# Adjacency-masked attention layer with MLP, layer norms and a final residual norm

A Trainium2 kernel in Tile, and a series of changes to it. Each change is traced through the code, then its result is given.

The fast path walks 1024 `items`, one per frame, 512-query chunk, half of the heads and block of 128 keys. TensorE makes the scores, VectorE adds the mask, ScalarE takes `Exp`, and TensorE accumulates values in PSUM, while GpSimd adds and accumulating DMAs build the softmax sums. Apart from frame 0's projections and the first chunk's mask, which run before the walk, projections, mask turning, denominators and tails are generators in `fill`. `advance` runs them at every step with `mb != 0`, handing out one or two PSUM banks and letting one holder at a time use the `turned` buffer. Tile orders the engines and gives a tile its slot at its first write; after the fast path, the range of the row sums decides whether `general_path` recomputes everything with a row maximum.

## The reference

~~~python
import numpy as np
import jax
import jax.numpy as jnp
def _softmax(x, axis=-1):
    return jax.nn.softmax(x, axis=axis)
def _gelu(x):
    return jax.nn.gelu(x, approximate=True)
def _silu(x):
    return jax.nn.silu(x)
def _sigmoid(x):
    return jax.nn.sigmoid(x)
def _layernorm(x, axis=-1, eps=1e-5):
    m = jnp.mean(x, axis=axis, keepdims=True)
    v = jnp.var(x, axis=axis, keepdims=True)
    return (x - m) / jnp.sqrt(v + eps)
def _scatter_add(tgt, idx, src, axis=0):
    return tgt.at[idx].add(src)
def _segment_sum(src, seg, n):
    return jax.ops.segment_sum(src, seg, n)
kernel_name = 'mk_adj_resnorm_d1_adj_256_054488'
def setup_inputs(seed: int = 0):
    np.random.seed(seed)
    _w = jnp.asarray
    def _rec_inputs():
        import jax
        import jax.numpy as jnp
        _gk = jax.random.key(seed)
        x = -7.109e-05 + 0.9999 * jax.random.normal(jax.random.fold_in(_gk, 1), (8, 2048, 256), jnp.float32)
        _a = jax.random.bernoulli(jax.random.fold_in(_gk, 2), 0.00390625, (2048, 2048))
        _a = jnp.logical_or(_a, jnp.swapaxes(_a, -1, -2))
        _a = jnp.logical_or(_a, jnp.eye(2048, dtype=bool))
        adj = _a.astype(jnp.int32)
        return x, adj
    x, adj = _rec_inputs()
    def _L0_gnn_setup():
        import jax, jax.numpy as jnp
        import numpy as np
        EPS = 1e-05
        def _layernorm(x, g, b):
            mu = jnp.mean(x, axis=-1, keepdims=True)
            var = jnp.mean(jnp.square(x - mu), axis=-1, keepdims=True)
            return (x - mu) * jax.lax.rsqrt(var + EPS) * g + b
        key = jax.random.key(seed)
        ks = jax.random.split(key, 8)
        F, N, C, H = (4096, 64, 256, 8)
        x = jax.random.normal(ks[0], (F, N, C), dtype=jnp.float32)
        adj = jax.random.randint(ks[1], (N, N), 0, 2, dtype=jnp.int32)
        adj = jnp.maximum(adj, jnp.eye(N, dtype=jnp.int32))
        s = 1.0 / np.sqrt(C)
        w_qkv = jax.random.normal(ks[2], (C, 3 * C), dtype=jnp.float32) * s
        w1 = jax.random.normal(ks[3], (C, C), dtype=jnp.float32) * s
        b1 = jnp.zeros((C,), dtype=jnp.float32)
        w2 = jax.random.normal(ks[4], (C, C), dtype=jnp.float32) * s
        b2 = jnp.zeros((C,), dtype=jnp.float32)
        ln1_g = jnp.ones((C,), jnp.float32)
        ln1_b = jnp.zeros((C,), jnp.float32)
        ln2_g = jnp.ones((C,), jnp.float32)
        ln2_b = jnp.zeros((C,), jnp.float32)
        return {'x': x, 'adj': adj, 'w_qkv': w_qkv, 'ln1_g': ln1_g, 'ln1_b': ln1_b, 'ln2_g': ln2_g, 'ln2_b': ln2_b, 'w1': w1, 'b1': b1, 'w2': w2, 'b2': b2}
    _L0_gnn_all = _L0_gnn_setup()
    _L0_gnn_in = {k: v for k, v in _L0_gnn_all.items() if k in ('w_qkv', 'ln1_g', 'ln1_b', 'ln2_g', 'ln2_b', 'w1', 'b1', 'w2', 'b2', )}
    del _L0_gnn_all
    return {
        "x": x,
        "adj": adj,
        "L0_gnn_w_qkv": _L0_gnn_in["w_qkv"],
        "L0_gnn_ln1_g": _L0_gnn_in["ln1_g"],
        "L0_gnn_ln1_b": _L0_gnn_in["ln1_b"],
        "L0_gnn_ln2_g": _L0_gnn_in["ln2_g"],
        "L0_gnn_ln2_b": _L0_gnn_in["ln2_b"],
        "L0_gnn_w1": _L0_gnn_in["w1"],
        "L0_gnn_b1": _L0_gnn_in["b1"],
        "L0_gnn_w2": _L0_gnn_in["w2"],
        "L0_gnn_b2": _L0_gnn_in["b2"],
    }
def reference(x, adj, L0_gnn_w_qkv, L0_gnn_ln1_g, L0_gnn_ln1_b, L0_gnn_ln2_g, L0_gnn_ln2_b, L0_gnn_w1, L0_gnn_b1, L0_gnn_w2, L0_gnn_b2):
    import jax
    import jax.numpy as jnp
    def _L0_gnn_ref(x, adj, w_qkv, ln1_g, ln1_b, ln2_g, ln2_b, w1, b1, w2, b2):
        import jax, jax.numpy as jnp
        import numpy as np
        EPS = 1e-05
        def _layernorm(x, g, b):
            mu = jnp.mean(x, axis=-1, keepdims=True)
            var = jnp.mean(jnp.square(x - mu), axis=-1, keepdims=True)
            return (x - mu) * jax.lax.rsqrt(var + EPS) * g + b
        F, N, C = x.shape
        H = 8
        D = C // H
        qkv = jnp.einsum('fnc,ck->fnk', x, w_qkv)
        q, k, v = jnp.split(qkv, 3, axis=-1)
        q = q.reshape(F, N, H, D)
        k = k.reshape(F, N, H, D)
        v = v.reshape(F, N, H, D)
        scores = jnp.einsum('fnhd,fmhd->fhnm', q, k) / jnp.sqrt(jnp.asarray(D, x.dtype))
        mask = (adj > 0)[None, None, :, :]
        scores = jnp.where(mask, scores, jnp.asarray(-1000000000.0, x.dtype))
        attn = jax.nn.softmax(scores, axis=-1)
        t = jnp.einsum('fhnm,fmhd->fnhd', attn, v).reshape(F, N, C)
        x = _layernorm(x + t, ln1_g, ln1_b)
        h = jax.nn.relu(jnp.einsum('fnc,cd->fnd', x, w1) + b1)
        f_out = jnp.einsum('fnd,dc->fnc', h, w2) + b2
        x = _layernorm(x + f_out, ln2_g, ln2_b)
        return x
    x = _layernorm(x + _L0_gnn_ref(x, adj, L0_gnn_w_qkv, L0_gnn_ln1_g, L0_gnn_ln1_b, L0_gnn_ln2_g, L0_gnn_ln2_b, L0_gnn_w1, L0_gnn_b1, L0_gnn_w2, L0_gnn_b2), axis=-1)
    return x
~~~

## The kernel

This version passes the check below.

~~~python
import math
from collections import deque
from contextlib import ExitStack
import concourse.bass as bass
import concourse.tile as tile
from concourse import mybir
from concourse._compat import with_exitstack
from concourse.masks import make_identity
F32 = mybir.dt.float32
BF16 = mybir.dt.bfloat16
I32 = mybir.dt.int32
F8 = mybir.dt.float8e5
AF = mybir.ActivationFunctionType
ALU = mybir.AluOpType
AX = mybir.AxisListType
P = 128
H = 8
D = 32
CH = 512
EPS = 1e-5
SUM_MIN = 1e-25
SUM_MAX = 1e19
BANK, TURNED = -1, -2
MASKED = -57344.0
BIG = 2.0 ** 64
LOWEST = -3.0e38
def stats(nc, small, t, mhalf):
    st = small.tile([P, nc.vector.BN_STATS_DIM], F32, name="st")
    nc.vector.bn_stats(st, t)
    mv = small.tile([P, nc.vector.BN_AGGR_DIM], F32, name="mv")
    nc.vector.bn_aggr(mv, st)
    rs = small.tile([P, 1], F32, name="rs")
    nc.gpsimd.tensor_scalar(rs, mv[:, 1:2], EPS, 1.0, op0=ALU.add, op1=ALU.mult)
    nc.gpsimd.tensor_tensor(rs, rs, mhalf, ALU.pow)
    return mv, rs
def normalize(nc, dst, t, mv, rs):
    nc.vector.tensor_scalar(dst, t, mv[:, 0:1], rs, op0=ALU.subtract, op1=ALU.mult)
@with_exitstack
def fast_path(ctx, tc, cst, x, adj, out, RS):
    nc = tc.nc
    F, N, C = x.shape
    NCK, TPC, MB = N // CH, CH // P, N // P
    dp = ctx.enter_context(tc.tile_pool(name="dp", bufs=1, space=bass.MemoryType.DRAM))
    mkp = ctx.enter_context(tc.tile_pool(name="mkp", bufs=2))
    ld = ctx.enter_context(tc.tile_pool(name="ld", bufs=3))
    kp = ctx.enter_context(tc.tile_pool(name="kp", bufs=2 * NCK + 2))
    qp = ctx.enter_context(tc.tile_pool(name="qp", bufs=NCK + 1))
    vp = ctx.enter_context(tc.tile_pool(name="vp", bufs=2 * NCK + 2))
    pp = ctx.enter_context(tc.tile_pool(name="pp", bufs=10))
    work = ctx.enter_context(tc.tile_pool(name="work", bufs=1))
    yp = ctx.enter_context(tc.tile_pool(name="yp", bufs=2))
    op = ctx.enter_context(tc.tile_pool(name="op", bufs=1))
    small = ctx.enter_context(tc.tile_pool(name="small", bufs=4))
    ps_s = [ctx.enter_context(tc.tile_pool(name=f"ps_s{i}", bufs=1, space=bass.MemoryType.PSUM)) for i in range(3)]
    ps_x = [ctx.enter_context(tc.tile_pool(name=f"ps_x{i}", bufs=1, space=bass.MemoryType.PSUM)) for i in range(2)]
    ctx.enter_context(tc.manual_schedule())
    ident, identb, wqkv, w1s, w2s = cst["ident"], cst["identb"], cst["wqkv"], cst["w1s"], cst["w2s"]
    state = {"pair": 0, "side": None, "turn": 0, "turned": False}
    def score_pair():
        i = state["pair"]
        state["pair"] = (i + 1) % 3
        return ps_s[i].tile([P, 2, CH], F32, name=f"s{i}")
    def bank(dt=F32):
        shape = [P, CH] if dt == F32 else [P, 2, CH]
        if state["side"] is not None:
            i = 1 - state["side"]
            return ps_x[i].tile(shape, dt, name=f"x{i}")
        i = state["turn"]
        state["turn"] = (i + 1) % 5
        pool = ps_s[i] if i < 3 else ps_x[i - 3]
        return pool.tile(shape, dt, name=f"s{i}" if i < 3 else f"x{i - 3}")
    MD = dp.tile([NCK, P, MB, CH], F8, name="md")
    MK = {}
    def turn_mask(qc, mc):
        if mc == 0:
            MK[0, qc] = mkp.tile([P, MB, CH], F8, name="mask")
        cv = ld.tile([P, TPC, CH], BF16, name="in")
        for half in range(2):
            t = ld.tile([P, 2, CH], I32, name="in")
            q0 = qc * CH + half * 2 * P
            nc.sync.dma_start(t, adj[q0:q0 + 2 * P, mc * CH:(mc + 1) * CH].rearrange("(j p) m -> p j m", p=P))
            nc.vector.tensor_scalar(cv[:, 2 * half:2 * half + 2, :], t, 0.0, MASKED, op0=ALU.is_le, op1=ALU.mult)
            yield 1
        yield 1
        for half in range(2):
            yield BANK
            ps = bank(BF16)
            for r in range(2):
                for j in range(TPC):
                    rr = 2 * half + r
                    nc.tensor.transpose(ps[:, r, j * P:(j + 1) * P], cv[:, j, rr * P:(rr + 1) * P], identb)
            nc.scalar.copy(MK[0, qc][:, mc * TPC + 2 * half:mc * TPC + 2 * half + 2, :], ps, saturate=False)
        if mc == NCK - 1:
            nc.sync.dma_start(MD[qc], MK[0, qc])
    def load_mask(f, qc):
        MK[f, qc] = mkp.tile([P, MB, CH], F8, name="mask")
        nc.sync.dma_start(MK[f, qc], MD[qc])
    QT, KT, V = {}, {}, {}
    def project(f, c):
        xc = ld.tile([P, TPC, C], F32, name="in")
        nc.sync.dma_start(xc, x[f, c * CH:(c + 1) * CH, :].rearrange("(j p) c -> p j c", p=P))
        yield 3
        yield TURNED
        state["turned"] = True
        xT = work.tile([P, 2, CH], F32, name="turned")
        for a in range(2):
            yield BANK
            ps = bank()
            for j in range(TPC):
                nc.tensor.transpose(ps[:, j * P:(j + 1) * P], xc[:, j, a * P:(a + 1) * P], ident)
            nc.scalar.copy(xT[:, a, :], ps)
        yield 1
        for store, pool, name, k0 in ((KT, kp, "kT", C), (QT, qp, "qT", 0)):
            if store is QT:
                QT[f, c] = pool.tile([P, 2, CH], F32, name=name)
            for g in range(2):
                if store is KT:
                    KT[f, c, g] = pool.tile([P, CH], F32, name=name)
                yield BANK
                ps = bank()
                for a in range(2):
                    nc.tensor.matmul(ps, wqkv[:, a, k0 + g * P:k0 + (g + 1) * P], xT[:, a, :],
                                     start=(a == 0), stop=(a == 1))
                nc.scalar.copy(KT[f, c, g] if store is KT else QT[f, c][:, g, :], ps)
        for g in range(2):
            yield BANK
            v = vp.tile([P, TPC, P], F32, name="v")
            ps = bank()
            for j in range(TPC):
                for a in range(2):
                    nc.tensor.matmul(ps[:, j * P:(j + 1) * P], xT[:, a, j * P:(j + 1) * P],
                                     wqkv[:, a, 2 * C + g * P:2 * C + (g + 1) * P], start=(a == 0), stop=(a == 1))
            nc.scalar.copy(v, ps.rearrange("p (j c) -> p j c", c=P))
            V[f, c, g] = v
        state["turned"] = False
    PT, O, OT, RC = {}, {}, {}, {}
    def scores(item):
        f, qc, g, mb = item
        pt = PT[item] = pp.tile([P, 4, CH], F32, name="p")
        ps2 = [score_pair() for _ in range(2)]
        for half in (1, 0):
            for j in range(2):
                r = D * (2 * half + j)
                nc.tensor.matmul(ps2[half][:, j, :], KT[f, mb // TPC, g][r:r + D, (mb % TPC) * P:(mb % TPC + 1) * P],
                                 QT[f, qc][r:r + D, g, :], start=True, stop=True)
        for half, ps in enumerate(ps2):
            nc.vector.tensor_tensor(pt[:, 2 * half:2 * half + 2, :], ps,
                                    MK[f, qc][:, mb, None, :].to_broadcast([P, 2, CH]), ALU.add)
        nc.scalar.activation(pt, pt, AF.Exp, scale=1.0 / math.sqrt(D))
    LAST = MB - 1
    def values(item):
        f, qc, g, mb = item
        grp = (f, qc, g)
        if mb == 0:
            i = state["side"]
            O[grp] = ps_x[i].tile([P, CH], F32, name=f"x{i}")
        for h in range(4):
            r = D * h
            nc.tensor.matmul(O[grp][r:r + D, :], V[f, mb // TPC, g][:, mb % TPC, r:r + D], PT[item][:, h, :],
                             start=(mb == 0), stop=(mb == LAST))
        if mb == LAST:
            OT[grp] = op.tile([P, CH], F32, name=f"oT{g}")
            nc.scalar.copy(OT[grp], O.pop(grp))
    POOLED = (0, 3, 5, 8, 10, 12, 14)
    MOVED = ((1, 4, 7, 11), (2, 6, 9, 13))
    SUM = 4
    def add_up(item):
        f, qc, g, mb = item
        for chain in MOVED:
            if mb in chain[1:]:
                nc.gpsimd.dma_start(PT[f, qc, g, chain[0]], PT.pop(item), accum_op=ALU.add)
        if mb in POOLED[1:]:
            first = PT[f, qc, g, POOLED[0]]
            nc.gpsimd.tensor_tensor(first, first, PT.pop(item), ALU.add)
    def norm(t):
        mv = small.tile([P, TPC, nc.vector.BN_AGGR_DIM], F32, name="mv")
        for j in range(TPC):
            st = small.tile([P, nc.vector.BN_STATS_DIM], F32, name="st")
            nc.vector.bn_stats(st, t[:, j, :])
            nc.vector.bn_aggr(mv[:, j, :], st)
            if j % 2:
                yield 1
        rs = small.tile([P, TPC], F32, name="rs")
        nc.gpsimd.tensor_scalar(rs, mv[:, :, 1], EPS, 1.0, op0=ALU.add, op1=ALU.mult)
        nc.gpsimd.tensor_tensor(rs, rs, cst["mhalf"], ALU.pow)
        nb = small.tile([P, TPC], F32, name="nb")
        nc.gpsimd.tensor_tensor(nb, mv[:, :, 0], rs, ALU.mult)
        nc.gpsimd.tensor_scalar(nb, nb, -1.0, 1.0, op0=ALU.mult, op1=ALU.mult)
        yield 2
        for j in range(TPC):
            nc.scalar.activation(t[:, j, :], t[:, j, :], AF.Identity, bias=nb[:, j:j + 1], scale=rs[:, j:j + 1])
        yield 1
    def rows(v):
        return v[:, None, :].to_broadcast([P, TPC, C])
    def denominator(f, qc, g):
        grp = (f, qc, g)
        terms = [PT.pop((f, qc, g, LAST))] + [PT.pop((f, qc, g, chain[0])) for chain in MOVED + (POOLED,)]
        yield BANK
        ps = bank()
        for n, term in enumerate(terms):
            for h in range(4):
                r = D * h
                nc.tensor.matmul(ps[r:r + D, :], cst["ones"], term[:, h, :], start=(n == 0), stop=(n == 3))
        dT = op.tile([P, CH], F32, name="dT")
        nc.scalar.copy(dT, ps)
        yield 1
        yield BANK
        ps = bank()
        for j in range(TPC):
            nc.tensor.transpose(ps[:, j * P:(j + 1) * P], dT[:, j * P:(j + 1) * P], ident)
        if g == 0:
            RC[f, qc] = op.tile([P, TPC, H], F32, name="rc")
        rc = RC[f, qc]
        den = ps.rearrange("p (j c) -> p j c", c=P)[:, :, ::D]
        nc.vector.reciprocal(rc[:, :, 4 * g:4 * g + 4], den)
        nc.vector.tensor_tensor(RS[:, 0], RS[:, 0], den, ALU.add)
        nc.vector.tensor_tensor(RS[:, 1], RS[:, 1], den, ALU.min)
        if g == 1:
            start(items.index((f, qc, g, LAST)) + SUM + 2, tail(f, qc), urgent=True)
    def tail(f, qc):
        rc = RC.pop((f, qc))
        xin = x[f, qc * CH:(qc + 1) * CH, :].rearrange("(j p) c -> p j c", p=P)
        y = yp.tile([P, TPC, C], F32, name="y")
        for gg in range(2):
            oT = OT.pop((f, qc, gg))
            yield BANK
            ps = bank()
            for j in range(TPC):
                nc.tensor.transpose(ps[:, j * P:(j + 1) * P], oT[:, j * P:(j + 1) * P], ident)
            nc.vector.tensor_tensor(y[:, :, gg * P:(gg + 1) * P].rearrange("p j (h d) -> p j h d", d=D),
                                    ps.rearrange("p (j h d) -> p j h d", h=4, d=D),
                                    rc[:, :, 4 * gg:4 * gg + 4, None].to_broadcast([P, TPC, 4, D]), ALU.mult)
        yield 1
        nc.gpsimd.dma_start(y, xin, accum_op=ALU.add)
        yield 5
        yield from norm(y)
        yield TURNED
        state["turned"] = True
        yT = work.tile([P, 2, CH], F32, name="turned")
        for a in range(2):
            yield BANK
            ps = bank()
            for j in range(TPC):
                nc.tensor.transpose(ps[:, j * P:(j + 1) * P], y[:, j, a * P:(a + 1) * P], ident)
            nc.scalar.activation(yT[:, a, :], ps, AF.Identity, bias=cst["be1c"][:, a:a + 1], scale=cst["g1c"][:, a:a + 1])
        yield 1
        nc.gpsimd.tensor_tensor(y, y, rows(cst["g1r"]), ALU.mult)
        nc.gpsimd.tensor_tensor(y, y, rows(cst["be1b2r"]), ALU.add)
        hT = work.tile([P, 2, CH], F32, name="hT")
        for d in range(2):
            yield BANK
            ps = bank()
            for a in range(2):
                nc.tensor.matmul(ps, w1s[:, a, d * P:(d + 1) * P], yT[:, a, :], start=(a == 0), stop=(a == 1))
            nc.scalar.activation(hT[:, d, :], ps, AF.Relu, bias=cst["b1s"][:, d:d + 1], scale=1.0)
        state["turned"] = False
        yield 1
        z = y
        for jj in range(0, TPC, 2):
            yield BANK
            ps = bank()
            for j in range(jj, jj + 2):
                for d in range(2):
                    nc.tensor.matmul(ps[:, (j - jj) * C:(j - jj + 1) * C], hT[:, d, j * P:(j + 1) * P], w2s[:, d, :],
                                     start=(d == 0), stop=(d == 1))
            nc.vector.tensor_tensor(z[:, jj:jj + 2, :], ps.rearrange("p (b c) -> p b c", c=C), z[:, jj:jj + 2, :], ALU.add)
        yield 1
        yield from norm(z)
        nc.gpsimd.tensor_tensor(z, z, rows(cst["g2r"]), ALU.mult)
        nc.gpsimd.tensor_tensor(z, z, rows(cst["be2r"]), ALU.add)
        nc.gpsimd.dma_start(z, xin, accum_op=ALU.add)
        yield 7
        yield from norm(z)
        nc.sync.dma_start(out[f, qc * CH:(qc + 1) * CH, :].rearrange("(j p) c -> p j c", p=P), z)
    fill = []
    def start(t, gen, urgent=False):
        fill.insert(0 if urgent else len(fill), [t, gen, 1])
    def advance(t, banks):
        for e in list(fill):
            while e[0] <= t:
                if e[2] == BANK:
                    if not banks:
                        break
                    banks -= 1
                elif e[2] == TURNED and state["turned"]:
                    break
                e[2] = next(e[1], None)
                if e[2] is None:
                    fill.remove(e)
                    break
                if e[2] > 0:
                    e[0] = t + e[2]
    def mask_ahead(qc):
        for mc in range(NCK):
            yield from turn_mask(qc, mc)
    items = [(f, qc, g, mb) for f in range(F) for qc in range(NCK) for g in range(2) for mb in range(MB)]
    LEAD = 2
    AHEAD = [(NCK - 2, 0, MB // 2), (NCK - 1, 0, MB // 2), (NCK - 1, 1, 0), (NCK - 1, 1, MB // 2)]
    for c in range(NCK):
        for _ in project(0, c):
            pass
        for _ in turn_mask(0, c):
            pass
    state["side"] = 0
    for k in range(LEAD):
        scores(items[k])
    for t, (f, qc, g, mb) in enumerate(items):
        if mb == 0 and t:
            state["side"] = 1 - state["side"]
        if f == 0 and g == 0 and mb == 0 and qc + 1 < NCK:
            start(t, mask_ahead(qc + 1))
        if g == 1 and mb == 0 and (f or qc == NCK - 1) and (f + 1 < F or qc + 1 < NCK):
            load_mask(f + (qc + 1) // NCK, (qc + 1) % NCK)
        if f + 1 < F and (qc, g, mb) in AHEAD:
            start(t, project(f + 1, AHEAD.index((qc, g, mb))))
        if mb:
            hurry = (g, qc) == (1, NCK - 1) or (f and g == qc == 0 and mb < MB // 2)
            advance(t, 2 if hurry and mb % 2 else 1)
        if t + LEAD < len(items):
            nf, _, ng, nmb = items[t + LEAD]
            t0 = t
            while (nf, nmb // TPC, 1) not in V:
                advance(t0, 1)
                t0 += 1
            scores(items[t + LEAD])
        values(items[t])
        add_up(items[t])
        if mb == LAST:
            start(t + SUM, denominator(f, qc, g), urgent=True)
    t = len(items)
    while fill:
        t += 1
        advance(t, 1)
@with_exitstack
def general_path(ctx, tc, cst, x, adj, out):
    nc = tc.nc
    F, N, C = x.shape
    NT, NCK, TPC = N // P, N // CH, CH // P
    keep = ctx.enter_context(tc.tile_pool(name="gkeep", bufs=1))
    wk = ctx.enter_context(tc.tile_pool(name="gwork", bufs=1))
    small = ctx.enter_context(tc.tile_pool(name="gsmall", bufs=2))
    psp = ctx.enter_context(tc.tile_pool(name="gps", bufs=2, space=bass.MemoryType.PSUM))
    ident = cst["ident"]
    wqkv, w1s, w2s = cst["wqkv"], cst["w1s"], cst["w2s"]
    qsel = keep.tile([P, 2], F32, name="qsel")
    for i in range(4):
        for par in range(2):
            nc.gpsimd.memset(qsel[i * D:(i + 1) * D, par:par + 1], 1.0 / math.sqrt(D) / BIG if i % 2 == par else 0.0)
    KT = keep.tile([P, 2, N], F32, name="gk")
    QT = keep.tile([P, 2, N], F32, name="gq")
    V = keep.tile([P, NT, C], F32, name="gv")
    with tc.For_i(0, F, 1) as f:
        for c in range(NCK):
            xc = wk.tile([P, TPC, C], F32, name="gx")
            nc.sync.dma_start(xc, x[bass.ds(f, 1), c * CH:(c + 1) * CH, :].rearrange("o (j p) c -> p (o j) c", p=P))
            xT = wk.tile([P, 2, CH], F32, name="gxT")
            ps = psp.tile([P, 2, CH], F32, name="g")
            for a in range(2):
                for j in range(TPC):
                    nc.tensor.transpose(ps[:, a, j * P:(j + 1) * P], xc[:, j, a * P:(a + 1) * P], ident)
            nc.scalar.copy(xT, ps)
            for dst, k0 in ((KT, C), (QT, 0)):
                ps = psp.tile([P, 2, CH], F32, name="g")
                for g in range(2):
                    for a in range(2):
                        nc.tensor.matmul(ps[:, g, :], wqkv[:, a, k0 + g * P:k0 + (g + 1) * P], xT[:, a, :],
                                         start=(a == 0), stop=(a == 1))
                nc.scalar.copy(dst[:, :, c * CH:(c + 1) * CH], ps)
            ps = psp.tile([P, 2, CH], F32, name="g")
            psv = ps.rearrange("p a (b c) -> p (a b) c", c=C)
            for j in range(TPC):
                for a in range(2):
                    nc.tensor.matmul(psv[:, j, :], xT[:, a, j * P:(j + 1) * P], wqkv[:, a, 2 * C:],
                                     start=(a == 0), stop=(a == 1))
            nc.scalar.copy(V[:, c * TPC:(c + 1) * TPC, :], psv)
        with tc.For_i(0, N, P) as n0:
            xs = wk.tile([P, C], F32, name="gxs")
            nc.sync.dma_start(xs, x[bass.ds(f, 1), bass.ds(n0, P), :].rearrange("o p c -> p (o c)"))
            ai = wk.tile([P, N], I32, name="gai")
            nc.sync.dma_start(ai, adj[bass.ds(n0, P), :])
            adjs = wk.tile([P, N], F32, name="gadj")
            nc.vector.tensor_scalar(adjs, ai, 0.0, -1.0, op0=ALU.is_le, op1=ALU.mult)
            q = wk.tile([P, 2, P], F32, name="gqn")
            nc.vector.tensor_copy(q, QT[:, :, bass.ds(n0, P)])
            qz = wk.tile([P, 2, 2, P], F32, name="gqz")
            for par in range(2):
                nc.vector.tensor_scalar(qz[:, :, par, :], q, qsel[:, par:par + 1], None, op0=ALU.mult)
            y = wk.tile([P, C], F32, name="gy")
            for h in range(H):
                g, i = divmod(h, 4)
                j, par = divmod(i, 2)
                sm = wk.tile([P, N], F32, name="gsm")
                mx = small.tile([P, NCK], F32, name="gmx")
                for mc in range(NCK):
                    ps = psp.tile([P, CH], F32, name="g")
                    nc.tensor.matmul(ps, qz[64 * j:64 * j + 64, g, par, :],
                                     KT[64 * j:64 * j + 64, g, mc * CH:(mc + 1) * CH], start=True, stop=True)
                    nc.vector.tensor_tensor_reduce(
                        out=sm[:, mc * CH:(mc + 1) * CH], in0=ps, in1=adjs[:, mc * CH:(mc + 1) * CH], scale=BIG,
                        scalar=LOWEST, op0=ALU.add, op1=ALU.max, accum_out=mx[:, mc:mc + 1])
                nb = small.tile([P, 1], F32, name="gnb")
                nc.vector.tensor_reduce(nb, mx, AX.X, ALU.max, negate=True)
                sums = small.tile([P, 1], F32, name="gsum")
                nc.scalar.activation(sm, sm, AF.Exp, bias=nb, scale=1.0, accum_out=sums)
                rsum = small.tile([P, 1], F32, name="grs")
                nc.vector.reciprocal(rsum, sums)
                o = psp.tile([P, D], F32, name="go")
                for mc in range(NCK):
                    pt = psp.tile([P, TPC, P], F32, name="g")
                    for r in range(TPC):
                        nc.tensor.transpose(pt[:, r, :], sm[:, mc * CH + r * P:mc * CH + (r + 1) * P], ident)
                    pts = wk.tile([P, TPC, P], F32, name="gpt")
                    nc.scalar.copy(pts, pt)
                    for r in range(TPC):
                        m = mc * TPC + r
                        nc.tensor.matmul(o, pts[:, r, :], V[:, m, h * D:(h + 1) * D], start=(m == 0), stop=(m == NT - 1))
                nc.vector.tensor_scalar(y[:, h * D:(h + 1) * D], o, rsum, None, op0=ALU.mult)
            nc.vector.tensor_tensor(y, y, xs, ALU.add)
            mv, rs = stats(nc, small, y, cst["mhalf"][:, 0:1])
            normalize(nc, y, y, mv, rs)
            nc.vector.tensor_tensor(y, y, cst["g1r"], ALU.mult)
            nc.vector.tensor_tensor(y, y, cst["be1r"], ALU.add)
            py = psp.tile([P, 2, P], F32, name="g")
            for a in range(2):
                nc.tensor.transpose(py[:, a, :], y[:, a * P:(a + 1) * P], ident)
            yT = wk.tile([P, 2, P], F32, name="gyT")
            nc.scalar.copy(yT, py)
            ph = psp.tile([P, 2, P], F32, name="g")
            for d in range(2):
                for a in range(2):
                    nc.tensor.matmul(ph[:, d, :], w1s[:, a, d * P:(d + 1) * P], yT[:, a, :], start=(a == 0), stop=(a == 1))
            hT = wk.tile([P, 2, P], F32, name="ghT")
            for d in range(2):
                nc.scalar.activation(hT[:, d, :], ph[:, d, :], AF.Relu, bias=cst["b1s"][:, d:d + 1], scale=1.0)
            pf = psp.tile([P, C], F32, name="g")
            for d in range(2):
                nc.tensor.matmul(pf, hT[:, d, :], w2s[:, d, :], start=(d == 0), stop=(d == 1))
            z = wk.tile([P, C], F32, name="gz")
            nc.vector.tensor_tensor(z, pf, y, ALU.add)
            nc.vector.tensor_tensor(z, z, cst["b2r"], ALU.add)
            mv, rs = stats(nc, small, z, cst["mhalf"][:, 0:1])
            normalize(nc, z, z, mv, rs)
            nc.vector.tensor_tensor(z, z, cst["g2r"], ALU.mult)
            nc.vector.tensor_tensor(z, z, cst["be2r"], ALU.add)
            nc.vector.tensor_tensor(z, z, xs, ALU.add)
            mv, rs = stats(nc, small, z, cst["mhalf"][:, 0:1])
            normalize(nc, z, z, mv, rs)
            nc.sync.dma_start(out[bass.ds(f, 1), bass.ds(n0, P), :].rearrange("o p c -> p (o c)"), z)
@with_exitstack
def kernel_body(
    ctx: ExitStack,
    tc: tile.TileContext,
    x: bass.AP,
    adj: bass.AP,
    w_qkv: bass.AP,
    ln1_g: bass.AP,
    ln1_b: bass.AP,
    ln2_g: bass.AP,
    ln2_b: bass.AP,
    w1: bass.AP,
    b1: bass.AP,
    w2: bass.AP,
    b2: bass.AP,
    out: bass.AP,
):
    nc = tc.nc
    F, N, C = x.shape
    assert C == H * D == 2 * P and N % CH == 0
    NCK, TPC = N // CH, CH // P
    const = ctx.enter_context(tc.tile_pool(name="const", bufs=1))
    cst = {}
    def weight(name, src):
        t = cst[name] = const.tile([P, 2, src.shape[1]], F32, name=name)
        nc.scalar.dma_start(t, src.rearrange("(a p) k -> p a k", p=P))
    def row_of(pool, name, v):
        t = cst[name] = pool.tile([P, C], F32, name=name)
        nc.scalar.dma_start(t, bass.AP(tensor=v.tensor, offset=v.offset, ap=[[0, P], [1, C]]))
    def cols_of(name, v):
        t = cst[name] = const.tile([P, 2], F32, name=name)
        nc.scalar.dma_start(t, v.rearrange("(a p) -> p a", p=P))
    weight("wqkv", w_qkv)
    weight("w1s", w1)
    weight("w2s", w2)
    cols_of("b1s", b1)
    cols_of("g1c", ln1_g)
    cols_of("be1c", ln1_b)
    for name, v in (("g1r", ln1_g), ("g2r", ln2_g), ("be2r", ln2_b), ("be1b2r", ln1_b)):
        row_of(const, name, v)
    with tc.tile_pool(name="tmp", bufs=1) as tmp:
        row_of(tmp, "b2r", b2)
        nc.gpsimd.tensor_tensor(cst["be1b2r"], cst["be1b2r"], cst.pop("b2r"), ALU.add)
    cst["ident"] = const.tile([P, P], F32, name="ident")
    make_identity(nc, cst["ident"])
    cst["identb"] = const.tile([P, P], BF16, name="identb")
    nc.vector.tensor_copy(cst["identb"], cst["ident"])
    cst["ones"] = const.tile([P, D], F32, name="ones")
    nc.gpsimd.memset(cst["ones"], 1.0)
    cst["mhalf"] = const.tile([P, TPC], F32, name="mhalf")
    nc.gpsimd.memset(cst["mhalf"], -0.5)
    RS = const.tile([P, 2, TPC, H // 2], F32, name="RS")
    nc.gpsimd.memset(RS[:, 0], 0.0)
    nc.gpsimd.memset(RS[:, 1], 1.0)
    fast_path(tc, cst, x, adj, out, RS)
    with tc.tile_pool(name="gd", bufs=1) as gd, \
            tc.tile_pool(name="gdp", bufs=1, space=bass.MemoryType.PSUM) as gdp:
        ok = gd.tile([P, 2], F32, name="ok")
        nc.vector.tensor_reduce(ok[:, 0:1], RS[:, 0].rearrange("p a b -> p (a b)"), AX.X, ALU.add)
        nc.vector.tensor_reduce(ok[:, 1:2], RS[:, 1].rearrange("p a b -> p (a b)"), AX.X, ALU.min)
        nc.vector.tensor_scalar(ok[:, 0:1], ok[:, 0:1], SUM_MAX, None, op0=ALU.is_le)
        nc.vector.tensor_scalar(ok[:, 1:2], ok[:, 1:2], SUM_MIN, None, op0=ALU.is_ge)
        ps = gdp.tile([2, 1], F32, name="okp")
        nc.tensor.matmul(ps, ok, cst["ones"][:, 0:1], start=True, stop=True)
        n_ok = gd.tile([2, 1], F32, name="nok")
        nc.vector.tensor_copy(n_ok, ps)
        ps1 = gdp.tile([1, 1], F32, name="okq")
        nc.tensor.matmul(ps1, n_ok, cst["ones"][0:2, 0:1], start=True, stop=True)
        bad = gd.tile([1, 1], I32, name="bad")
        nc.vector.tensor_scalar(bad, ps1, 2.0 * P, None, op0=ALU.is_lt)
        flag = nc.values_load(bad[0:1, 0:1], min_val=0, max_val=1)
    with tc.If(flag > 0):
        with tc.tile_pool(name="grow", bufs=1) as grow:
            row_of(grow, "be1r", ln1_b)
            row_of(grow, "b2r", b2)
            general_path(tc, cst, x, adj, out)
_PRE = "L0_gnn_"
_INS = ["x", "adj"] + [_PRE + n for n in ("w_qkv", "ln1_g", "ln1_b", "ln2_g", "ln2_b", "w1", "b1", "w2", "b2")]
_OUTS = [((8, 2048, 256), "float32")]
def kernel(**inputs):
    import numpy as _np
    import concourse.bacc as _bacc
    import concourse.tile as _tile
    from concourse import mybir as _mybir
    from concourse.bass_utils import run_bass_kernel_spmd as _run
    nc = _bacc.Bacc("TRN2", target_bir_lowering=False, num_devices=1)
    arrays, args = {}, []
    for name in _INS:
        a = _np.ascontiguousarray(inputs[name])
        arrays[f"in_{name}_dram"] = a
        args.append(nc.dram_tensor(f"in_{name}_dram", a.shape, _mybir.dt.from_np(a.dtype), kind="ExternalInput").ap())
    for i, (shape, dtype) in enumerate(_OUTS):
        dt = _mybir.dt.from_np(_np.dtype(dtype))
        args.append(nc.dram_tensor(f"out_{i}_dram", shape, dt, kind="ExternalOutput").ap())
    with _tile.TileContext(nc) as tc:
        kernel_body(tc, *args)
    r = _run(nc, [arrays], core_ids=[0])
    return r.results[0]["out_0_dram"]
~~~

## The check

Each version is built for the chip and then run in the instruction-level simulator with its race detector on. The run must end, and the outputs must be finite and agree with the reference within bounds. A version can fail by a data race (a PSUM bank conflict among them), a semaphore race, a deadlock, NaN or inf, wrong values, a read of memory that it has not written, or a refusal by the build. The simulator fills memory that was never written with NaN and refuses most reads of bytes that still belong to an earlier tile. Tile gives a tile its slot at its first write; tiles of one tag take their slots in the order in which the code first writes them, while other ready work may be reordered; a deadlock over slots is found when the kernel is built.

## Change 1, to the kernel above

~~~diff
--- before.py
+++ after.py
@@ -20,7 +20,7 @@
 EPS = 1e-5
 SUM_MIN = 1e-25
 SUM_MAX = 1e19
-BANK, TURNED = -1, -2
+BANK, TURNED, ROOM, INPUTS = -1, -2, -3, -10
 MASKED = -57344.0
 BIG = 2.0 ** 64
 LOWEST = -3.0e38
@@ -40,11 +40,12 @@
     nc = tc.nc
     F, N, C = x.shape
     NCK, TPC, MB = N // CH, CH // P, N // P
+    LD = 3
     dp = ctx.enter_context(tc.tile_pool(name="dp", bufs=1, space=bass.MemoryType.DRAM))
     mkp = ctx.enter_context(tc.tile_pool(name="mkp", bufs=2))
-    ld = ctx.enter_context(tc.tile_pool(name="ld", bufs=3))
+    ld = ctx.enter_context(tc.tile_pool(name="ld", bufs=LD))
     kp = ctx.enter_context(tc.tile_pool(name="kp", bufs=2 * NCK + 2))
-    qp = ctx.enter_context(tc.tile_pool(name="qp", bufs=NCK + 1))
+    qp = ctx.enter_context(tc.tile_pool(name="qp", bufs=2 * NCK + 2))
     vp = ctx.enter_context(tc.tile_pool(name="vp", bufs=2 * NCK + 2))
     pp = ctx.enter_context(tc.tile_pool(name="pp", bufs=10))
     work = ctx.enter_context(tc.tile_pool(name="work", bufs=1))
~~~

The change raises the qp pool from NCK + 1 to 2 * NCK + 2 buffers, names the ld buffer count LD, and defines the constants ROOM and INPUTS. Two things are to be checked: whether qp's larger reservation fits in each SBUF partition beside pp, kp, vp and the other open pools, and whether every value that a generator yields keeps its meaning in advance.

Pools take their space in the order of the `ctx.enter_context` lines, on top of `const`. That pool holds about 15.1 KiB per partition: `wqkv` 6 KiB, `w1s` and `w2s` 4 KiB, four rows 4 KiB, then the identities, `ones`, `RS` and the small columns. Next come `mkp` with 2 x 8 = 16 KiB, `ld` 3 x 4 = 12, `kp` 10 x 2 = 20, `qp` now 10 x 4 = 40, `vp` 10 x 2 = 20 and `pp` 10 x 8 = 80. The sum is 203.1 KiB.

The Trainium skill's SBUF page leaves about 208 KiB per partition after the descriptor scratch, so less than 5 KiB remains. `work` opens next with two `[P, 2, CH]` F32 tags, `turned` and `hT`, of 4 KiB each. Its 8 KiB do not fit.

At the second place, no generator yields `ROOM` or `INPUTS`, `BANK` and `TURNED` keep -1 and -2, and `LD` is still 3. The build stops at the `work` pool.

Verdict: the build refuses it.

Result: the version was refused by the build.

~~~text
ValueError: Not enough space for pool "work" with 8 kb per partition, max_allocated=0 in MemoryType.SB. There was 4.71875 kb per partition left
  Pool allocated at kernel.py:51
  line 545, in kernel: kernel_body(tc, *args)
~~~

## Change 2, to the kernel above

~~~diff
--- before.py
+++ after.py
@@ -161,8 +161,9 @@
         if mb == LAST:
             OT[grp] = op.tile([P, CH], F32, name=f"oT{g}")
             nc.scalar.copy(OT[grp], O.pop(grp))
-    POOLED = (0, 3, 5, 8, 10, 12, 14)
-    MOVED = ((1, 4, 7, 11), (2, 6, 9, 13))
+    POOLED = (0, 3, 6, 8, 11, 13, 15)
+    MOVED = ((1, 4, 7, 10), (2, 5, 9, 12))
+    ALONE = 14
     SUM = 4
     def add_up(item):
         f, qc, g, mb = item
@@ -178,8 +179,7 @@
             st = small.tile([P, nc.vector.BN_STATS_DIM], F32, name="st")
             nc.vector.bn_stats(st, t[:, j, :])
             nc.vector.bn_aggr(mv[:, j, :], st)
-            if j % 2:
-                yield 1
+            yield 1
         rs = small.tile([P, TPC], F32, name="rs")
         nc.gpsimd.tensor_scalar(rs, mv[:, :, 1], EPS, 1.0, op0=ALU.add, op1=ALU.mult)
         nc.gpsimd.tensor_tensor(rs, rs, cst["mhalf"], ALU.pow)
@@ -189,12 +189,12 @@
         yield 2
         for j in range(TPC):
             nc.scalar.activation(t[:, j, :], t[:, j, :], AF.Identity, bias=nb[:, j:j + 1], scale=rs[:, j:j + 1])
-        yield 1
+            yield 1
     def rows(v):
         return v[:, None, :].to_broadcast([P, TPC, C])
     def denominator(f, qc, g):
         grp = (f, qc, g)
-        terms = [PT.pop((f, qc, g, LAST))] + [PT.pop((f, qc, g, chain[0])) for chain in MOVED + (POOLED,)]
+        terms = [PT.pop((f, qc, g, ALONE))] + [PT.pop((f, qc, g, chain[0])) for chain in MOVED + (POOLED,)]
         yield BANK
         ps = bank()
         for n, term in enumerate(terms):
@@ -207,7 +207,7 @@
         yield BANK
         ps = bank()
         for j in range(TPC):
-            nc.tensor.transpose(ps[:, j * P:(j + 1) * P], dT[:, j * P:(j + 1) * P], ident)
+            nc.tensor.transpose(ps[:, j * P:(j + 1) * P], dT[:, j::TPC], ident)
         if g == 0:
             RC[f, qc] = op.tile([P, TPC, H], F32, name="rc")
         rc = RC[f, qc]
@@ -219,14 +219,14 @@
             start(items.index((f, qc, g, LAST)) + SUM + 2, tail(f, qc), urgent=True)
     def tail(f, qc):
         rc = RC.pop((f, qc))
-        xin = x[f, qc * CH:(qc + 1) * CH, :].rearrange("(j p) c -> p j c", p=P)
+        xin = x[f, qc * CH:(qc + 1) * CH, :].rearrange("(p j) c -> p j c", p=P)
         y = yp.tile([P, TPC, C], F32, name="y")
         for gg in range(2):
             oT = OT.pop((f, qc, gg))
             yield BANK
             ps = bank()
             for j in range(TPC):
-                nc.tensor.transpose(ps[:, j * P:(j + 1) * P], oT[:, j * P:(j + 1) * P], ident)
+                nc.tensor.transpose(ps[:, j * P:(j + 1) * P], oT[:, j::TPC], ident)
             nc.vector.tensor_tensor(y[:, :, gg * P:(gg + 1) * P].rearrange("p j (h d) -> p j h d", d=D),
                                     ps.rearrange("p (j h d) -> p j h d", h=4, d=D),
                                     rc[:, :, 4 * gg:4 * gg + 4, None].to_broadcast([P, TPC, 4, D]), ALU.mult)
@@ -245,6 +245,7 @@
             nc.scalar.activation(yT[:, a, :], ps, AF.Identity, bias=cst["be1c"][:, a:a + 1], scale=cst["g1c"][:, a:a + 1])
         yield 1
         nc.gpsimd.tensor_tensor(y, y, rows(cst["g1r"]), ALU.mult)
+        yield 1
         nc.gpsimd.tensor_tensor(y, y, rows(cst["be1b2r"]), ALU.add)
         hT = work.tile([P, 2, CH], F32, name="hT")
         for d in range(2):
@@ -267,11 +268,13 @@
         yield 1
         yield from norm(z)
         nc.gpsimd.tensor_tensor(z, z, rows(cst["g2r"]), ALU.mult)
+        yield 1
         nc.gpsimd.tensor_tensor(z, z, rows(cst["be2r"]), ALU.add)
+        yield 1
         nc.gpsimd.dma_start(z, xin, accum_op=ALU.add)
         yield 7
         yield from norm(z)
-        nc.sync.dma_start(out[f, qc * CH:(qc + 1) * CH, :].rearrange("(j p) c -> p j c", p=P), z)
+        nc.sync.dma_start(out[f, qc * CH:(qc + 1) * CH, :].rearrange("(p j) c -> p j c", p=P), z)
     fill = []
     def start(t, gen, urgent=False):
         fill.insert(0 if urgent else len(fill), [t, gen, 1])
~~~

The change regroups the softmax partial sums, interleaves the tail's query rows by TPC, and adds yields to norm and tail. Two things are to be checked: whether a newer tail, inserted at the front of fill, writes y and hT only after the earlier users of those slots have issued their last reads, and whether dT, oT, xin and out share one row order.

A step is an index of `items`. `norm` now takes ten steps. `tail(0, 1)` first writes `y` at step 69, waits at `TURNED` from 87 to 91 for `project(1, 0)`, and enters its third `norm` at 124: `rs` at 129, activations at 131 to 134, store at 135. `tail(0, 2)` holds the other `yp` slot from 101. `hT` is clear, last read at 127.

Group (0, 3, 1) ends at 127, its denominator takes banks at 131 and 132, and `fill.insert(0 if urgent else len(fill), [t, gen, 1])` puts `tail(0, 3)` in front, to run from 133. Its first `tensor_tensor` into `y` finds both slots held and stalls VectorE. Its second `ps = bank()` needs `x1`, whose one slot that `tensor_tensor` must release, so TensorE stalls. The following `scores` cannot feed its `Exp`; behind that `Exp`, in ScalarE's FIFO, sits the last activation of `tail(0, 1)`, which its store needs. `tail(0, 2)` needs `bn_stats` on stalled VectorE.

Rows agree: query `4p + j` in `dT`, `oT`, `xin` and `out`. The circle stays closed.

Verdict: it deadlocks.

Result: the version deadlocked.

~~~text
DeadlockException: Deadlock detected!
Tile x1_3570 (needed by I-3571, InstMatmult from kernel.py::229) is waiting for a slot of tag 'x1' (without tag= or offset=, a tile's tag is its name) of pool 'ps_x1' (bufs=1); all of that tag's slots are held by x1_3564.
Tile y_3563 (needed by I-3569, InstTensorTensor from kernel.py::230) is waiting for a slot of tag 'y' (without tag= or offset=, a tile's tag is its name) of pool 'yp' (bufs=2); all of that tag's slots are held by y_1962, y_2751.
If the tiles on a line above must be live at the same time, raise bufs= for their tag or give some of them another tag.
  line 546, in kernel: with _tile.TileContext(nc) as tc:
~~~

## Change 3, to the kernel above

~~~diff
--- before.py
+++ after.py
@@ -189,7 +189,7 @@
         yield 2
         for j in range(TPC):
             nc.scalar.activation(t[:, j, :], t[:, j, :], AF.Identity, bias=nb[:, j:j + 1], scale=rs[:, j:j + 1])
-        yield 1
+            yield 1
     def rows(v):
         return v[:, None, :].to_broadcast([P, TPC, C])
     def denominator(f, qc, g):
~~~

The change moves norm's last yield into its loop, so the four activations are spread over four steps. Two things are to be checked: whether each longer tail issues its last access to y before a later tail needs that yp slot, and whether hT in work is fully read before another tail writes it.

A step is an index of `items`; steps with `mb == 0` have no `advance`. `norm` now spans eight steps: two of statistics, `rs`, the `yield 2`, and four activations. The tails of frame 0 first write `y` at steps 37, 69, 101 and 133 and store at 84, 122, 153 and 180. The next frame's first two write at 165 and 197. With two `yp` slots each write needs the store of the tail two before it: 84 before 101, 122 before 133, 153 before 165, 180 before 197. The slowest, `tail(0, 1)`, waits at `TURNED` from 85 to 91 for `project(1, 0)` and still uses 53 of 64 steps. Later frames repeat every 128 steps without `mask_ahead`, so none is slower.

`hT` is written by the `AF.Relu` line in `tail`, run once for each `d`, and read by the `w2s` matmuls. From first write to last read the four tails occupy steps 55 to 58, 94 to 98, 124 to 127 and 151 to 154, and the next one starts at 183. At least 24 steps separate a last read from the next write.

Verdict: it passes the check.

Result: the version passed the check.

## Change 4, to the kernel above

~~~diff
--- before.py
+++ after.py
@@ -245,6 +245,7 @@
             nc.scalar.activation(yT[:, a, :], ps, AF.Identity, bias=cst["be1c"][:, a:a + 1], scale=cst["g1c"][:, a:a + 1])
         yield 1
         nc.gpsimd.tensor_tensor(y, y, rows(cst["g1r"]), ALU.mult)
+        yield 1
         nc.gpsimd.tensor_tensor(y, y, rows(cst["be1b2r"]), ALU.add)
         hT = work.tile([P, 2, CH], F32, name="hT")
         for d in range(2):
~~~

The change adds a yield in tail between the multiplication of y by g1r and the addition of be1b2r. Two things are to be checked: whether hT and the two y slots are always released by an earlier tail before a later one first writes them, and whether holding state["turned"] one step longer still lets every project finish before scores needs its tiles.

A step is an index of `items`. In frame 0 the tails first write `y` at steps 37, 69, 101 and 133 and store at 77, 121, 139 and 170; the next two tails write at 165 and 197. Two `yp` slots ask for 77 before 101, 121 before 133, 139 before 165 and 170 before 197, and all four hold. `hT` is in use from 55 to 58, 95 to 103, 119 to 121 and 149 to 152, so the closest pair is 16 steps apart. Later frames repeat this every 128 steps, without mask work.

The new yield lies between `state["turned"] = True` and `state["turned"] = False`. `tail(0, 2)` holds the buffer from 115 to 119, and `project(1, 2)` claims it in the same pass at 119. The four projects end at 91, 114, 126 and 135. `scores` first needs their tiles at 126, 130, 134 and 138. The line `while (nf, nmb // TPC, 1) not in V:` also runs `advance` until a project has ended, so `scores` is never written ahead of its tiles.

Verdict: it passes the check.

Result: the version passed the check.

## Change 5, to the kernel above

~~~diff
--- before.py
+++ after.py
@@ -161,8 +161,9 @@
         if mb == LAST:
             OT[grp] = op.tile([P, CH], F32, name=f"oT{g}")
             nc.scalar.copy(OT[grp], O.pop(grp))
-    POOLED = (0, 3, 5, 8, 10, 12, 14)
-    MOVED = ((1, 4, 7, 11), (2, 6, 9, 13))
+    POOLED = (0, 3, 6, 8, 11, 13, 15)
+    MOVED = ((1, 4, 7, 10), (2, 5, 9, 12))
+    ALONE = 14
     SUM = 4
     def add_up(item):
         f, qc, g, mb = item
@@ -178,8 +179,7 @@
             st = small.tile([P, nc.vector.BN_STATS_DIM], F32, name="st")
             nc.vector.bn_stats(st, t[:, j, :])
             nc.vector.bn_aggr(mv[:, j, :], st)
-            if j % 2:
-                yield 1
+            yield 1
         rs = small.tile([P, TPC], F32, name="rs")
         nc.gpsimd.tensor_scalar(rs, mv[:, :, 1], EPS, 1.0, op0=ALU.add, op1=ALU.mult)
         nc.gpsimd.tensor_tensor(rs, rs, cst["mhalf"], ALU.pow)
@@ -189,12 +189,12 @@
         yield 2
         for j in range(TPC):
             nc.scalar.activation(t[:, j, :], t[:, j, :], AF.Identity, bias=nb[:, j:j + 1], scale=rs[:, j:j + 1])
-        yield 1
+            yield 1
     def rows(v):
         return v[:, None, :].to_broadcast([P, TPC, C])
     def denominator(f, qc, g):
         grp = (f, qc, g)
-        terms = [PT.pop((f, qc, g, LAST))] + [PT.pop((f, qc, g, chain[0])) for chain in MOVED + (POOLED,)]
+        terms = [PT.pop((f, qc, g, ALONE))] + [PT.pop((f, qc, g, chain[0])) for chain in MOVED + (POOLED,)]
         yield BANK
         ps = bank()
         for n, term in enumerate(terms):
@@ -207,7 +207,7 @@
         yield BANK
         ps = bank()
         for j in range(TPC):
-            nc.tensor.transpose(ps[:, j * P:(j + 1) * P], dT[:, j * P:(j + 1) * P], ident)
+            nc.tensor.transpose(ps[:, j * P:(j + 1) * P], dT[:, j::TPC], ident)
         if g == 0:
             RC[f, qc] = op.tile([P, TPC, H], F32, name="rc")
         rc = RC[f, qc]
@@ -216,17 +216,17 @@
         nc.vector.tensor_tensor(RS[:, 0], RS[:, 0], den, ALU.add)
         nc.vector.tensor_tensor(RS[:, 1], RS[:, 1], den, ALU.min)
         if g == 1:
-            start(items.index((f, qc, g, LAST)) + SUM + 2, tail(f, qc), urgent=True)
+            start(items.index((f, qc, g, LAST)) + SUM + 2, tail(f, qc), 1)
     def tail(f, qc):
         rc = RC.pop((f, qc))
-        xin = x[f, qc * CH:(qc + 1) * CH, :].rearrange("(j p) c -> p j c", p=P)
+        xin = x[f, qc * CH:(qc + 1) * CH, :].rearrange("(p j) c -> p j c", p=P)
         y = yp.tile([P, TPC, C], F32, name="y")
         for gg in range(2):
             oT = OT.pop((f, qc, gg))
             yield BANK
             ps = bank()
             for j in range(TPC):
-                nc.tensor.transpose(ps[:, j * P:(j + 1) * P], oT[:, j * P:(j + 1) * P], ident)
+                nc.tensor.transpose(ps[:, j * P:(j + 1) * P], oT[:, j::TPC], ident)
             nc.vector.tensor_tensor(y[:, :, gg * P:(gg + 1) * P].rearrange("p j (h d) -> p j h d", d=D),
                                     ps.rearrange("p (j h d) -> p j h d", h=4, d=D),
                                     rc[:, :, 4 * gg:4 * gg + 4, None].to_broadcast([P, TPC, 4, D]), ALU.mult)
@@ -245,6 +245,7 @@
             nc.scalar.activation(yT[:, a, :], ps, AF.Identity, bias=cst["be1c"][:, a:a + 1], scale=cst["g1c"][:, a:a + 1])
         yield 1
         nc.gpsimd.tensor_tensor(y, y, rows(cst["g1r"]), ALU.mult)
+        yield 1
         nc.gpsimd.tensor_tensor(y, y, rows(cst["be1b2r"]), ALU.add)
         hT = work.tile([P, 2, CH], F32, name="hT")
         for d in range(2):
@@ -271,10 +272,11 @@
         nc.gpsimd.dma_start(z, xin, accum_op=ALU.add)
         yield 7
         yield from norm(z)
-        nc.sync.dma_start(out[f, qc * CH:(qc + 1) * CH, :].rearrange("(j p) c -> p j c", p=P), z)
+        nc.sync.dma_start(out[f, qc * CH:(qc + 1) * CH, :].rearrange("(p j) c -> p j c", p=P), z)
     fill = []
-    def start(t, gen, urgent=False):
-        fill.insert(0 if urgent else len(fill), [t, gen, 1])
+    def start(t, gen, rank=2):
+        fill.append([t, gen, 1, rank])
+        fill.sort(key=lambda e: e[3])
     def advance(t, banks):
         for e in list(fill):
             while e[0] <= t:
@@ -326,7 +328,7 @@
         values(items[t])
         add_up(items[t])
         if mb == LAST:
-            start(t + SUM, denominator(f, qc, g), urgent=True)
+            start(t + SUM, denominator(f, qc, g), 0)
     t = len(items)
     while fill:
         t += 1
~~~

The change regroups the partial sums, interleaves the tail's rows by TPC, adds yields, and orders fill by rank instead of urgent insertion. Two things are to be checked: whether the longer tails under the new ranks release y and hT before a later tail first writes them, and whether dT, oT, xin and out all use the same row order.

`fill.sort(key=lambda e: e[3])` is stable: denominators come first, then tails from old to new, then masks and projects. A step is an index of `items`. `norm` takes ten steps, and the tails of frame 0 first write `y` at steps 37, 69, 102 and 133 and store at 91, 131, 156 and 185. The next two write at 165 and 197. Each write follows the store of the tail two before it; the closest pair is 131 before 133. `hT` is in use from 58 to 61, 95 to 101, 125 to 127 and 152 to 155, never by two tails. Later frames have no `mask_ahead` and repeat every 128 steps.

`project` keeps query columns in natural order. `dT[:, j::TPC]` and `oT[:, j::TPC]` both put query `4p + j` at partition `p`, block `j`, and "(p j) c -> p j c" names that same row in `xin` and `out`. `POOLED`, `MOVED` and `ALONE` list each of the 16 blocks once, in four terms that match `stop=(n == 3)`.

Verdict: it passes the check.

Result: the version passed the check.

## Change 6, on top of change 5

~~~diff
--- before.py
+++ after.py
@@ -179,7 +179,8 @@
             st = small.tile([P, nc.vector.BN_STATS_DIM], F32, name="st")
             nc.vector.bn_stats(st, t[:, j, :])
             nc.vector.bn_aggr(mv[:, j, :], st)
-            yield 1
+            if j % 2:
+                yield 1
         rs = small.tile([P, TPC], F32, name="rs")
         nc.gpsimd.tensor_scalar(rs, mv[:, :, 1], EPS, 1.0, op0=ALU.add, op1=ALU.mult)
         nc.gpsimd.tensor_tensor(rs, rs, cst["mhalf"], ALU.pow)
@@ -268,7 +269,9 @@
         yield 1
         yield from norm(z)
         nc.gpsimd.tensor_tensor(z, z, rows(cst["g2r"]), ALU.mult)
+        yield 1
         nc.gpsimd.tensor_tensor(z, z, rows(cst["be2r"]), ALU.add)
+        yield 1
         nc.gpsimd.dma_start(z, xin, accum_op=ALU.add)
         yield 7
         yield from norm(z)
~~~

The change makes norm yield after every second bn_aggr again and adds two yields around the be2r addition in tail. Two things are to be checked: whether each tail issues its final store of y before a later tail first writes that yp slot, and whether hT's readers are all issued before another tail writes hT under the new spacing.

A step is an index of `items`. `norm` now takes eight steps instead of ten, three times per tail, and the two new yields add two. The tails of frame 0 first write `y` at steps 37, 69, 102 and 133, and the next two at 165 and 197. Their stores come at 87, 129, 154 and 183. Two `yp` slots ask for 87 before 102, 129 before 133, 154 before 165 and 183 before 197, and each holds. The slowest is `tail(0, 1)`, which waits at `TURNED` from 85 to 91 while `project(1, 0)` collects its banks. Later frames have no `mask_ahead` and repeat every 128 steps.

`hT` is written after a tail has claimed `turned`, and its last reader is the second `w2s` bank. The four tails use it from 56 to 59, 95 to 101, 125 to 127 and 152 to 155, and the next tail starts at 184. Older tails stand ahead of newer ones in `fill`, so a newer one cannot take the older one's last bank.

Verdict: it passes the check.

Result: the version passed the check.

## Change 7, on top of change 5

~~~diff
--- before.py
+++ after.py
@@ -20,7 +20,7 @@
 EPS = 1e-5
 SUM_MIN = 1e-25
 SUM_MAX = 1e19
-BANK, TURNED = -1, -2
+BANK, TURNED, ROOM = -1, -2, -3
 MASKED = -57344.0
 BIG = 2.0 ** 64
 LOWEST = -3.0e38
@@ -55,7 +55,7 @@
     ps_x = [ctx.enter_context(tc.tile_pool(name=f"ps_x{i}", bufs=1, space=bass.MemoryType.PSUM)) for i in range(2)]
     ctx.enter_context(tc.manual_schedule())
     ident, identb, wqkv, w1s, w2s = cst["ident"], cst["identb"], cst["wqkv"], cst["w1s"], cst["w2s"]
-    state = {"pair": 0, "side": None, "turn": 0, "turned": False}
+    state = {"pair": 0, "side": None, "turn": 0, "turned": False, "tails": 0}
     def score_pair():
         i = state["pair"]
         state["pair"] = (i + 1) % 3
@@ -207,7 +207,7 @@
         yield BANK
         ps = bank()
         for j in range(TPC):
-            nc.tensor.transpose(ps[:, j * P:(j + 1) * P], dT[:, j::TPC], ident)
+            nc.tensor.transpose(ps[:, j * P:(j + 1) * P], dT[:, j * P:(j + 1) * P], ident)
         if g == 0:
             RC[f, qc] = op.tile([P, TPC, H], F32, name="rc")
         rc = RC[f, qc]
@@ -218,6 +218,8 @@
         if g == 1:
             start(items.index((f, qc, g, LAST)) + SUM + 2, tail(f, qc), 1)
     def tail(f, qc):
+        yield ROOM
+        state["tails"] += 1
         rc = RC.pop((f, qc))
         xin = x[f, qc * CH:(qc + 1) * CH, :].rearrange("(p j) c -> p j c", p=P)
         y = yp.tile([P, TPC, C], F32, name="y")
@@ -268,11 +270,14 @@
         yield 1
         yield from norm(z)
         nc.gpsimd.tensor_tensor(z, z, rows(cst["g2r"]), ALU.mult)
+        yield 1
         nc.gpsimd.tensor_tensor(z, z, rows(cst["be2r"]), ALU.add)
+        yield 1
         nc.gpsimd.dma_start(z, xin, accum_op=ALU.add)
         yield 7
         yield from norm(z)
         nc.sync.dma_start(out[f, qc * CH:(qc + 1) * CH, :].rearrange("(p j) c -> p j c", p=P), z)
+        state["tails"] -= 1
     fill = []
     def start(t, gen, rank=2):
         fill.append([t, gen, 1, rank])
@@ -284,7 +289,7 @@
                     if not banks:
                         break
                     banks -= 1
-                elif e[2] == TURNED and state["turned"]:
+                elif e[2] == TURNED and state["turned"] or e[2] == ROOM and state["tails"] == 2:
                     break
                 e[2] = next(e[1], None)
                 if e[2] is None:
~~~

The change caps running tails at two through ROOM, adds two yields in tail, and transposes dT in contiguous blocks. Two things are to be checked: whether the rc values computed from dT belong to the same query rows as the oT[:, j::TPC] values they scale, and whether a tail waiting at ROOM reads its oT and rc tiles before the next group overwrites them.

`project` stores queries in natural column order, so a column of `dT` or `oT` is a query number within the chunk. `dT[:, j * P:(j + 1) * P]` puts query `128j + p` at partition `p`, block `j` of `den`, and `reciprocal` writes it to `rc[p, j]`. `tail` still transposes `oT[:, j::TPC]`, which puts query `4p + j` there, and multiplies by the same `rc[p, j]`. The two agree only where `3p = 127j`, at (0, 0) and (127, 3). The other 510 of 512 queries are divided by another query's softmax sum. `RS` only bounds the sums, and a permuted set of them passes, so `general_path` does not repair this.

At the second place, `yield ROOM` stands ahead of `RC.pop` and `OT.pop`. At step 133 of `items`, `tail(0, 1)` stores and lowers `state["tails"]` earlier in the same pass, so `tail(0, 3)` goes on and reads both `oT` tiles. The next copy into `oT0` is at step 143 and the next `rc` at 148. The buffers are safe; the scaling is wrong.

Verdict: it gives wrong values.

Result: the version gave wrong values.

~~~text
output 0 (8, 2048, 256): relative error 1.294e-01 (under 2e-2 is asked for); farthest at (4, 509, 221): -3.361664056777954 for 0.3210248649120331
~~~

## Change 8, on top of change 5

~~~diff
--- before.py
+++ after.py
@@ -268,7 +268,9 @@
         yield 1
         yield from norm(z)
         nc.gpsimd.tensor_tensor(z, z, rows(cst["g2r"]), ALU.mult)
+        yield 1
         nc.gpsimd.tensor_tensor(z, z, rows(cst["be2r"]), ALU.add)
+        yield 1
         nc.gpsimd.dma_start(z, xin, accum_op=ALU.add)
         yield 7
         yield from norm(z)
~~~

The change adds two yields in tail, one before and one after the addition of be2r to z. Two things are to be checked: whether a tail lengthened by two steps still issues its last access to y before a later tail first writes that yp slot, and whether z is complete in program order before the accumulating DMA from xin.

A step is an index of `items`. With two steps more, the tails of frame 0 store at steps 92, 133, 158 and 187, and first write `y` at 37, 69, 102 and 133; the next two write at 165 and 197. Two `yp` slots need 92 before 102, 158 before 165 and 187 before 197, which hold. The remaining pair shares step 133: `tail(0, 1)` stores and `tail(0, 3)` makes its first write. `fill` is sorted by rank with a stable sort, so the older tail comes first in `for e in list(fill)`. Its store is written ahead of the new tail's transposes, and the new write only waits for it. Later frames have no mask work and repeat every 128 steps.

`z = y` is one tile, and the product with `g2r`, the sum with `be2r` and `nc.gpsimd.dma_start(z, xin, accum_op=ALU.add)` keep their order in the generator. Each names all of `z`, so Tile makes each wait for the one before. Work placed between them by the yields belongs to other tiles.

Verdict: it passes the check.

Result: the version passed the check.

## Change 9, on top of change 8

~~~diff
--- before.py
+++ after.py
@@ -226,7 +226,7 @@
             yield BANK
             ps = bank()
             for j in range(TPC):
-                nc.tensor.transpose(ps[:, j * P:(j + 1) * P], oT[:, j::TPC], ident)
+                nc.tensor.transpose(ps[:, j * P:(j + 1) * P], oT[:, j * P:(j + 1) * P], ident)
             nc.vector.tensor_tensor(y[:, :, gg * P:(gg + 1) * P].rearrange("p j (h d) -> p j h d", d=D),
                                     ps.rearrange("p (j h d) -> p j h d", h=4, d=D),
                                     rc[:, :, 4 * gg:4 * gg + 4, None].to_broadcast([P, TPC, 4, D]), ALU.mult)
~~~

The change makes tail transpose oT in contiguous blocks of P columns instead of with stride TPC. Two things are to be checked: whether each transposed oT row is the same query as the rc entry taken from dT[:, j::TPC] that scales it, and whether the rows of y match the "(p j)" order in which xin is added and out is written.

A column of `oT` is a query number within the chunk, because `project` writes block `j` of the transposed input at `j * P`. `oT[:, j * P:(j + 1) * P]` therefore puts query `128j + p` at partition `p`, block `j`. `rc[p, j]` comes from `dT[:, j::TPC]` and belongs to query `4p + j`. The `ALU.mult` into `y` pairs them at the same `[p, j]`. They agree only where `3p = 127j`, which is (0, 0) and (127, 3), so 510 of 512 queries carry another query's divisor.

The second place fails with it. `xin` and the store to `out` use "(p j) c -> p j c", so `y[p, j]` is added to and written as row `4p + j`. At `p = 1`, `j = 0` the attention numerator of query 1 is divided by the sum of query 4, added to row 4 of `x` and stored as row 4. The denominators themselves are unchanged, so the range test on `RS` does not call `general_path`, and the misplaced rows remain in the output.

Verdict: it gives wrong values.

Result: the version gave wrong values.

~~~text
output 0 (8, 2048, 256): relative error 3.006e-01 (under 2e-2 is asked for); farthest at (3, 486, 112): 3.4181301593780518 for -0.5924450159072876
~~~
